# A change to a kernel

A Trainium2 kernel in Tile for eight cores. Each change is traced through the code before it is run; then its result is given, and at the end why.

## The inputs

From the reference program:

~~~python
kernel_name = 'mk_cond_resid_d2_seqx_r4_eee6aa'
~~~

The reference program's inputs, by name, type and shape, before any split over the cores:

~~~text
x: bfloat16 [8, 512, 256]
cond_8: bfloat16 [8, 8]
L0_cond_skill_gate: bfloat16 [8, 256, 1024]
L0_cond_skill_up: bfloat16 [8, 256, 1024]
L0_cond_skill_down: bfloat16 [8, 1024, 256]
L0_cond_shared_gate: bfloat16 [256, 1024]
L0_cond_shared_up: bfloat16 [256, 1024]
L0_cond_shared_down: bfloat16 [1024, 256]
L1_cond_W_base: bfloat16 [256, 256]
L1_cond_b_base: bfloat16 [256]
L1_cond_As: bfloat16 [8, 16, 256]
L1_cond_Bs: bfloat16 [8, 256, 16]
~~~

## The kernel

This version passes the check below.

~~~python
import concourse.bass as bass
import concourse.tile as tile
from concourse import mybir
from concourse.libnrt import (
    PhysicalAddress,
    get_dma_mask_from_physical,
    logical_to_physical_core_id,
)
BF16 = mybir.dt.bfloat16
F32 = mybir.dt.float32
U32 = mybir.dt.uint32
ACT = mybir.ActivationFunctionType
ALU = mybir.AluOpType
ENG = mybir.EngineType
P = 128
T = 512
H = 256
I = 1024
NI = I // P
CHUNKS = [(0, 128, 4), (128, 128, 4), (256, 112, 4), (368, 96, 4), (464, 48, 8)]
def input_shard_spec():
    mesh = ("core_a", "core_b", "hbm")
    return {"x": (mesh, None, None), "cond_8": (mesh, None)}
def body(nc, tc, cp, wp, pp, osb, ins):
    x, cond = ins["x"], ins["cond_8"]
    sk = [ins["L0_cond_skill_gate"], ins["L0_cond_skill_up"], ins["L0_cond_skill_down"]]
    sh = [ins["L0_cond_shared_gate"], ins["L0_cond_shared_up"], ins["L0_cond_shared_down"]]
    w_base, b_base = ins["L1_cond_W_base"], ins["L1_cond_b_base"]
    As, Bs = ins["L1_cond_As"], ins["L1_cond_Bs"]
    xn = [cp.tile([P, 2, H], BF16, name=f"xn{h}") for h in range(2)]
    xv = x[0].rearrange("(h q p) c -> h p q c", p=P, q=2)
    sw = [
        cp.tile([P, 2, I], BF16, name="swg"),
        cp.tile([P, 2, I], BF16, name="swu"),
        cp.tile([P, NI, H], BF16, name="swd"),
    ]
    condb = cp.tile([P, 8], BF16, name="condb")
    sv = [sh[j].rearrange("(k p) i -> p k i", p=P) for j in range(2)]
    sv.append(sh[2].rearrange("(k p) h -> p k h", p=P))
    def load_s(j, a, b):
        if j < 2:
            nc.sync.dma_start(out=sw[j][:, :, a * P : b * P], in_=sv[j][:, :, a * P : b * P])
        else:
            nc.sync.dma_start(out=sw[j][:, a:b, :], in_=sv[j][:, a:b, :])
    nc.sync.dma_start(out=xn[0][:], in_=xv[0])
    load_s(0, 0, 2)
    load_s(1, 0, 2)
    nc.sync.dma_start(out=xn[1][:], in_=xv[1])
    load_s(0, 2, 8)
    load_s(1, 2, 8)
    load_s(2, 0, 2)
    nc.sync.dma_start(out=condb[:], in_=cond[0:1, :].to_broadcast([P, 8]))
    load_s(2, 2, 4)
    load_s(2, 4, 8)
    warm = cp.tile([P, T], BF16, name="warm")
    nc.vector.memset(warm[:], 0.0)
    tiny = cp.tile([P, 1], BF16, name="tiny")
    nc.scalar.activation(out=tiny[:], in_=warm[:, 0:1], func=ACT.Gelu_apprx_tanh)
    ident = cp.tile([P, P], BF16, name="ident")
    nc.gpsimd.memset(ident[:], 0.0)
    nc.gpsimd.affine_select(
        out=ident[:], in_=ident[:], compare_op=ALU.not_equal, fill=1.0,
        base=0, pattern=[[-1, P]], channel_multiplier=1,
    )
    ones = cp.tile([1, P], BF16, name="ones")
    nc.gpsimd.memset(ones[:], 1.0)
    wb = cp.tile([P, 2, H], BF16, name="wb")
    asb = cp.tile([P, H], BF16, name="asb")
    bsb = cp.tile([P, 2, 8, 16], BF16, name="bsb")
    bb = cp.tile([P, H], BF16, name="bb")
    wer = cp.tile([P, 1], BF16, name="wer")
    wps = pp.tile([P, T], F32, name="wps", tag="g")
    def warm_up(n):
        nc.tensor.matmul(wps[:, 0:n], warm[:, 0:P], warm[:, 0:n], start=True, stop=True)
    for n in (512, 512, 512, 512):
        warm_up(n)
    xT = cp.tile([P, 2, T], BF16, name="xT")
    def transpose_x(q):
        src = xn[q // 2][:, q % 2, :]
        tp = [pp.tile([P, P], BF16, name="tp", tag="misc" if ct else "y") for ct in range(2)]
        for ct in range(2):
            nc.tensor.transpose(tp[ct][:], src[:, ct * P : ct * P + P], ident[:])
        nc.vector.tensor_copy(xT[:, 0, q * P : q * P + P], tp[0][:])
        nc.scalar.activation(out=xT[:, 1, q * P : q * P + P], in_=tp[1][:], func=ACT.Copy)
    cf = cp.tile([P, 8], F32, name="cf")
    mx = cp.tile([P, 8], F32, name="mx")
    mi = cp.tile([P, 8], U32, name="mi")
    dif = cp.tile([P, 2], F32, name="dif")
    we = cp.tile([P, 2], F32, name="we")
    def router():
        nc.vector.tensor_copy(cf[:], condb[:])
        nc.vector.max(out=mx[:], in_=cf[:])
        nc.vector.max_index(out=mi[:], in_max=mx[:], in_values=cf[:])
        nc.vector.tensor_tensor(out=dif[:, 0:1], in0=mx[:, 0:1], in1=mx[:, 1:2], op=ALU.subtract)
        nc.vector.tensor_tensor(out=dif[:, 1:2], in0=mx[:, 1:2], in1=mx[:, 0:1], op=ALU.subtract)
    def weights_of_experts():
        nc.scalar.activation(out=we[:], in_=dif[:], func=ACT.Tanh, scale=0.5)
        nc.vector.tensor_scalar(out=we[:], in0=we[:], scalar1=0.5, scalar2=0.5, op0=ALU.mult, op1=ALU.add)
    def misc_loads():
        nc.sync.dma_start(out=wb[:], in_=w_base.rearrange("(k p) c -> p k c", p=P))
        nc.sync.dma_start(out=asb[:], in_=As.rearrange("e r c -> (e r) c"))
        nc.sync.dma_start(out=bb[:], in_=b_base.rearrange("(a o) -> a o", a=1).to_broadcast([P, H]))
        nc.sync.dma_start(
            out=wer[:], in_=cond.rearrange("a (e o) -> (a e) o", o=1).to_broadcast([8, 16])
        )
        for ot in range(2):
            nc.sync.dma_start(
                out=bsb[:, ot, :, :], in_=Bs[:, ot * P : ot * P + P, :].rearrange("e o r -> o e r")
            )
    ew = []
    def load_experts():
        for e in range(2):
            ev = nc.sync.value_load(mi[0:1, e : e + 1], min_val=0, max_val=7)
            tiles = [
                cp.tile([P, 2, I], BF16, name=f"ewg{e}"),
                cp.tile([P, 2, I], BF16, name=f"ewu{e}"),
                cp.tile([P, NI, H], BF16, name=f"ewd{e}"),
            ]
            for j in range(3):
                nc.sync.dma_start(
                    out=tiles[j][:],
                    in_=sk[j][bass.ds(ev, 1), :, :].rearrange("o (k p) i -> p (o k) i", p=P),
                )
            ew.append(tiles)
            if e == 0:
                misc_loads()
    TS = CHUNKS[-1][0]
    x1a = cp.tile([P, 2, TS], F32, name="x1a")
    hs = cp.tile([P, NI, T], BF16, name="hs")
    def mm2(dst, w, it, a, b):
        for k in range(2):
            nc.tensor.matmul(
                dst, w[:, k, it * P : it * P + P], xT[:, k, a:b],
                start=(k == 0), stop=(k == 1), skip_group_check=True,
            )
    def act_mul(g, u, hh):
        ga = wp.tile(list(g.shape), BF16, name="ga", tag="ga")
        nc.scalar.activation(out=ga[:], in_=g[:], func=ACT.Gelu_apprx_tanh)
        nc.vector.tensor_tensor(out=hh, in0=u[:], in1=ga[:], op=ALU.mult)
    def gu(wg, wu, its, t0, tn, scal, split=1):
        g = pp.tile([P, len(its), tn], F32, name="g", tag="g")
        u = pp.tile([P, len(its), tn], F32, name="u", tag="u")
        for n, it in enumerate(its):
            mm2(g[:, n, :], wg, it, t0, t0 + tn)
        for n, it in enumerate(its):
            mm2(u[:, n, :], wu, it, t0, t0 + tn)
        ga = wp.tile(list(g.shape), BF16, name="ga", tag="ga")
        nc.scalar.activation(out=ga[:], in_=g[:], func=ACT.Gelu_apprx_tanh)
        m = len(its) // split
        hh = [wp.tile([P, m, tn], BF16, name="hh", tag=f"hh{s}") for s in range(split)]
        for s in range(split):
            nc.vector.scalar_tensor_tensor(
                out=hh[s][:], in0=u[:, s * m : s * m + m, :], scalar=scal,
                in1=ga[:, s * m : s * m + m, :], op0=ALU.mult, op1=ALU.mult,
            )
        return lambda n: hh[n // m][:, n % m, :]
    def down(wd, its, rhs, dst, first, last, ht_major=False, own_bank=False, start_at=None):
        order = [(n, ht) for n in range(len(its)) for ht in range(2)]
        if ht_major:
            order.sort(key=lambda a: a[1])
        for n, ht in order:
            it = its[n]
            nc.tensor.matmul(
                dst(ht), wd[:, it, ht * P : ht * P + P], rhs(n),
                start=(first and n == 0 and (own_bank or ht == 0)) or (n, ht) == start_at,
                stop=(last and n == len(its) - 1),
                skip_group_check=True,
            )
    msb = cp.tile([P, 2, H], BF16, name="msb")
    bsT = cp.tile([P, H], BF16, name="bsT")
    def prep_a():
        wsc = cp.tile([P, 1], F32, name="wsc")
        nc.vector.tensor_scalar(out=wsc[:], in0=wer[:], scalar1=2.0, scalar2=None, op0=ALU.mult)
        tp = pp.tile([P, H], BF16, name="tpb", tag="y")
        for ot in range(2):
            nc.tensor.transpose(
                tp[:, ot * P : ot * P + P], bsb[:, ot, :, :].rearrange("p e r -> p (e r)"), ident[:]
            )
        nc.vector.tensor_scalar(out=bsT[:], in0=tp[:], scalar1=wsc[:, 0:1], scalar2=None, op0=ALU.mult)
    def prep_b():
        for ct in range(2):
            mp = pp.tile([P, H], F32, name="mp", tag="y")
            nc.tensor.matmul(mp[:], asb[:, ct * P : ct * P + P], bsT[:], start=True, stop=False,
                             skip_group_check=True)
            for ot in range(2):
                nc.tensor.matmul(
                    mp[:, ot * P : ot * P + P], wb[:, ot, ct * P : ct * P + P], ident[:],
                    start=False, stop=(ot == 1), skip_group_check=True,
                )
            o = (1 - ct) * P
            d = ct * P
            nc.vector.tensor_copy(msb[:, ct, o : o + P], mp[:, o : o + P])
            nc.vector.tensor_tensor(
                out=msb[:, ct, d : d + P], in0=mp[:, d : d + P], in1=ident[:], op=ALU.add
            )
    fins = []
    def final(k, t0, tn, y):
        x1 = wp.tile([P, 2, tn], BF16, name="x1", tag="x1")
        nc.vector.tensor_tensor(out=x1[:], in0=y[:], in1=x1a[:, :, t0 : t0 + tn], op=ALU.add)
        def pe():
            fo = pp.tile([P, H], F32, name="fo", tag="misc")
            for ct in range(2):
                nc.tensor.matmul(
                    fo[:tn, :], x1[:, ct, :], msb[:, ct, :], start=(ct == 0), stop=(ct == 1)
                )
            nc.vector.tensor_tensor(out=osb[k][:tn, :], in0=fo[:tn, :], in1=bb[:tn, :], op=ALU.add)
        fins.append(pe)
    pend = []
    def push(fn, depth=1):
        pend.append(fn)
        while len(pend) > depth:
            pend.pop(0)()
    transpose_x(0)
    transpose_x(1)
    g01 = [pp.tile([P, T], F32, name="g", tag="g") for _ in range(2)]
    u01 = [pp.tile([P, T], F32, name="u", tag="u") for _ in range(2)]
    for q in range(2):
        for it in range(2):
            mm2(g01[it][:, q * P : q * P + P], sw[0], it, q * P, q * P + P)
    mm2(u01[0][:, 0:256], sw[1], 0, 0, 256)
    transpose_x(2)
    transpose_x(3)
    mm2(u01[1][:, 0:256], sw[1], 1, 0, 256)
    for it in range(2):
        mm2(g01[it][:, 256:512], sw[0], it, 256, 512)
        mm2(u01[it][:, 256:512], sw[1], it, 256, 512)
        act_mul(g01[it], u01[it], hs[:, it, :])
    router()
    load_experts()
    yacc = [pp.tile([P, TS], F32, name=f"yacc{ht}", tag="y") for ht in range(2)]
    for it in range(NI):
        if it > 1:
            g = pp.tile([P, T], F32, name="g", tag="misc" if it == 2 else "g")
            u = pp.tile([P, T], F32, name="u", tag="misc" if it == 2 else "u")
            mm2(g[:], sw[0], it, 0, T)
            mm2(u[:], sw[1], it, 0, T)
            act_mul(g, u, hs[:, it, :])
        if it == 2:
            weights_of_experts()
        def dn(it=it):
            down(sw[2], [it], lambda n: hs[:, it, 0:TS], lambda ht: yacc[ht][:], it == 0, it == NI - 1,
                 own_bank=True)
            if it == NI - 1:
                for ht in range(2):
                    nc.vector.tensor_tensor(
                        out=x1a[:, ht, :], in0=yacc[ht][:], in1=xT[:, ht, 0:TS], op=ALU.add
                    )
        push(dn, 2 if it < 6 else 1)
    def filler(a, b):
        down(sw[2], list(range(a, b)), lambda n: hs[:, a + n, TS:T], lambda ht: yl[ht][:], False, False)
    n = 0
    nk = len(CHUNKS)
    for k, (t0, tn, per) in enumerate(CHUNKS):
        lastc = k == nk - 1
        if lastc:
            yl = [pp.tile([P, tn], F32, name=f"yl{ht}", tag="y") for ht in range(2)]
            y = None
        else:
            y = pp.tile([P, 2, tn], F32, name="y", tag="misc" if k in (0, 3) else "y")
        for e in range(2):
            for i0 in range(0, NI, per):
                its = list(range(i0, i0 + per))
                first, end = e == 0 and i0 == 0, e == 1 and i0 + per == NI
                hh = gu(ew[e][0], ew[e][1], its, t0, tn, we[:, e : e + 1],
                        split=1)
                n += 1
                if lastc and end:
                    fins.pop(0)()
                def dn(e=e, its=its, hh=hh, y=y, k=k, t0=t0, tn=tn, end=end, first=first, lastc=lastc):
                    if lastc and first:
                        nc.tensor.matmul(yl[1][:], ident[:], xT[:, 1, t0 : t0 + tn],
                                         start=True, stop=False, skip_group_check=True)
                    down(ew[e][2], its, hh,
                         (lambda ht: yl[ht][:]) if lastc else (lambda ht: y[:, ht, :]),
                         first and not lastc, end, ht_major=lastc and end,
                         start_at=(0, 0) if lastc and first else None)
                    if end and not lastc:
                        final(k, t0, tn, y)
                push(dn)
                if n == 2:
                    prep_a()
                if n == 3:
                    prep_b()
                if fins and not lastc and i0 > 0:
                    fins.pop(0)()
    t0, tn, _ = CHUNKS[-1]
    filler(0, NI)
    pend.pop(0)()
    x1 = [wp.tile([P, tn], BF16, name=f"x1l{ht}", tag=f"x1l{ht}") for ht in range(2)]
    nc.vector.tensor_tensor(out=x1[0][:], in0=yl[0][:], in1=xT[:, 0, t0 : t0 + tn], op=ALU.add)
    nc.scalar.activation(out=x1[1][:], in_=yl[1][:], func=ACT.Copy)
    fo = [pp.tile([P, P], F32, name=f"fol{o}", tag="misc") for o in range(2)]
    for o in range(2):
        nc.tensor.matmul(fo[o][:tn, :], ones[:, 0:tn], bb[0:1, o * P : o * P + P], start=True, stop=False,
                         skip_group_check=True)
    for ct in range(2):
        for o in range(2):
            nc.tensor.matmul(
                fo[o][:tn, :], x1[ct][:], msb[:, ct, o * P : o * P + P],
                start=False, stop=(ct == 1), skip_group_check=True,
            )
    nc.vector.tensor_copy(osb[nk - 1][:tn, 0:P], fo[0][:tn, :])
    nc.scalar.activation(out=osb[nk - 1][:tn, P:H], in_=fo[1][:tn, :], func=ACT.Copy)
def kernel(tc, ins, outs):
    nc = tc.nc
    out = outs[0]
    with (
        tc.tile_pool(name="const", bufs=1) as cp,
        tc.tile_pool(name="work", bufs=3) as wp,
        tc.tile_pool(name="ps", bufs=2, space=bass.MemoryType.PSUM) as pp,
    ):
        recv = cp.tile([P, 8, len(CHUNKS), H], BF16, name="recv")
        osb = [cp.tile([P, H], BF16, name=f"osb{k}") for k in range(len(CHUNKS))]
        with tc.collective(
            replica_groups=[list(range(8))], shared_outs=[recv[:]], sems=len(CHUNKS)
        ) as cc:
            with tc.manual_schedule(engines={ENG.PE, ENG.DVE, ENG.Activation}):
                body(nc, tc, cp, wp, pp, osb, ins)
            for arm in tc.SwitchCoreId([ENG.Pool, ENG.SP], n=512):
                node = arm.node_id_4
                rank = arm.logical % 8
                base = arm.logical - rank
                if rank != 0:
                    dst = PhysicalAddress.from_phys(logical_to_physical_core_id(base, node & 1), node_id=node)
                    mask = get_dma_mask_from_physical(arm.pa.phys, dst.phys)
                    for k, (t0, tn, _) in enumerate(CHUNKS):
                        cc.remote_dma(
                            recv[:tn, rank, k, :], osb[k][:tn, :], remote_sem=cc.sems[k],
                            pid=dst.pnc, routing_id=dst.rid, dma_engine_mask=mask,
                        )
                else:
                    tot = 0
                    cc.wait_entry_barrier(synchronizes=[recv[:]])
                    dst = logical_to_physical_core_id(base, node & 1)
                    for r in range(1, 8):
                        src = logical_to_physical_core_id(base + r, node & 1)
                        tot += bin(get_dma_mask_from_physical(src, dst)).count("1")
                    for k, (t0, tn, _) in enumerate(CHUNKS):
                        nc.sync.dma_start(out=out[0, t0 : t0 + tn, :], in_=osb[k][:tn, :])
                        cc.wait_inc(cc.sems[k], tot, acquire=[recv[:, :, k, :]])
                        nc.sync.dma_start(
                            out=out[1:8, t0 : t0 + tn, :].rearrange("b t c -> t b c"),
                            in_=recv[:tn, 1:8, k, :],
                        )
~~~

## The check

Each version is built for the chip and then run in the instruction-level simulator with its race detector on. The run must end, and the outputs must be finite and agree with the reference within bounds. A version can fail by a data race, a semaphore race, a deadlock, NaN or inf, wrong values, a read of memory that it has not written, or a refusal by the build. The simulator fills memory that was never written with NaN and refuses most reads of bytes that still belong to an earlier tile. Tile gives a tile its slot at its first write; tiles of one tag take their slots in the order in which the code first writes them, while other ready work may be reordered; a deadlock over slots is found when the kernel is built.

## Change 1, to the kernel above

~~~diff
--- before.py
+++ after.py
@@ -17,7 +17,7 @@
 H = 256
 I = 1024
 NI = I // P
-CHUNKS = [(0, 128, 4), (128, 128, 4), (256, 112, 4), (368, 96, 4), (464, 48, 8)]
+CHUNKS = [(0, 128, 4), (128, 128, 4), (256, 128, 4), (384, 80, 4), (464, 48, 8)]
 def input_shard_spec():
     mesh = ("core_a", "core_b", "hbm")
     return {"x": (mesh, None, None), "cond_8": (mesh, None)}
@@ -265,6 +265,7 @@
                         split=1)
                 n += 1
                 if lastc and end:
+                    filler(0, 2)
                     fins.pop(0)()
                 def dn(e=e, its=its, hh=hh, y=y, k=k, t0=t0, tn=tn, end=end, first=first, lastc=lastc):
                     if lastc and first:
@@ -284,7 +285,7 @@
                 if fins and not lastc and i0 > 0:
                     fins.pop(0)()
     t0, tn, _ = CHUNKS[-1]
-    filler(0, NI)
+    filler(2, NI)
     pend.pop(0)()
     x1 = [wp.tile([P, tn], BF16, name=f"x1l{ht}", tag=f"x1l{ht}") for ht in range(2)]
     nc.vector.tensor_tensor(out=x1[0][:], in0=yl[0][:], in1=xT[:, 0, t0 : t0 + tn], op=ALU.add)
~~~

### Trace

1. The diff, hunk by hunk.
   - `CHUNKS`: the third chunk grows from 112 to 128 tokens and the fourth becomes (384, 80). This touches the widths of g, u, `y`, `x1`, `osb`, `recv` rows and the DMA row ranges.
   - In the last chunk's `end` branch, `filler(0, 2)` is added before `fins.pop(0)()`. It touches `yl[0]`, `yl[1]` (tag "y"), `sw[2]` and `hs`.
   - After the loop, `filler(0, NI)` becomes `filler(2, NI)`, on the same tiles.

2. Do the new chunks cover the tokens? 0+128=128, +128=256, +128=384, +80=464, +48=512, so they do. `TS = CHUNKS[-1][0]` stays 464, so `x1a`, `yacc` and the filler's columns `TS:T` keep their widths.

3. Does any tile outgrow a bank or a partition limit? For k=2, g is 4 × 128 × 4 = 2048 bytes, exactly one bank, as in chunks 0 and 1. `y` is 2 × 128 × 4 = 1024 bytes. For k=3, g is 4 × 80 × 4 = 1280 bytes. `fo[:tn, :]` and `osb[k][:tn, :]` reach 128 rows, within P. `ga` and `hh` need 1024 bytes, already the largest use of those tags. Fits.

4. Do sender and receiver agree? Both loops unpack `t0, tn` from the one `CHUNKS`, and the send `recv[:tn, rank, k, :]` matches the read `recv[:tn, 1:8, k, :]`. The list still has five entries, so `sems=len(CHUNKS)` and `tot` per chunk are unaffected.

5. Are the filler's operands available? `yl` is bound in the k=4 branch before either call. `hs` was filled by `act_mul` for all eight values of it, and its `dn` calls were popped through the same `pend` list. `sw[2]` is loaded. `filler(0, 2)` and `filler(2, NI)` together name 0..7 once each. Index coverage is complete.

6. Can "y" slots block? The later users of the tag are tpb, mp, mp, y1, y2, yl0, yl1. The last reader of y2 is `final`, run when chunk 3's first push pops chunk 2's last `dn`; that is long before chunk 4. The first write of `yl` now comes slightly earlier, still after those reads. No slot cycle appears.

7. Which matmul starts the `yl` groups? Only the deferred `dn` of k=4, e=0: `nc.tensor.matmul(yl[1][:], ident[:], ... start=True` and `start_at=(0, 0) if lastc and first` for `yl[0]`. The filler passes `False, False`, so none of its matmuls starts.

8. When does that `dn` run? With `per` = 8, each expert has one trip. At e=0, `push(dn)` leaves pend = [dn e0], having popped chunk 3's last. At e=1, `gu` is emitted, then the branch `if lastc and end:` emits `filler(0, 2)`; only then does `push(dn)` pop dn e0. The Tensor queue, held in written order by `manual_schedule`, therefore carries: gu e1, filler its 0 and 1 into both `yl`, the k=3 `fo` matmuls, then dn e0.

9. What remains of those filler products? The Trainium skill's PSUM page says `first_mm` clears the bits of the whole bank over its quadrants, then overwrites the output. The identity matmul overwrites all 48 columns of `yl[1]`; the (0, 0) matmul overwrites all 48 of `yl[0]`. Both span 128 partitions. Shared-expert slices it=0 and 1 are erased. Later `filler(2, NI)` adds only six of eight slices.

10. Do the early filler matmuls do other harm? They accumulate wherever bits remain set. y1 and y2 set columns 0..255 of their banks, so columns 0..47 hold an old partial sum that is added to. If the simulator counts this add as a read of an earlier tile's bytes, it stops there. Otherwise the junk is overwritten in step 9 and stays finite.

11. Does anything restore the loss? dn e1 adds expert 1 only, and `x1[0]` and `x1[1]` read `yl` directly. Tokens 464..511 lose a quarter of the shared-expert sum on every schedule.

12. Weighing: the chunk resizing closes cleanly. The moved filler precedes its own group's start, so its contribution is lost with certainty. The forecast is finite wrong values; a refusal at the stale accumulation is the main alternative.

Verdict before the run: it gives wrong values (chance of passing: 3 in 100).

### Result

The version read memory that it had not written, or went out of bounds.

~~~text
concourse.bass_interp.WorkerFailure: Worker process crashed during simulation: 1 (exit code 1), 2 (exit code 1), 3 (exit code 1), 4 (exit code 1), 5 (exit code 1), 6 (exit code 1), 7 (exit code 1), 8 (exit code 1)
Worker 1 raised RuntimeError: Attempt to read data for psum tensor yl0_844 (id: 70) accessed memory that's potentially conflicting with
- y_463 (line 259, id: 40)
(The other workers' errors are in this exception's `raised`, and on stderr.)
~~~

## Trying a fix

Steps 8 and 10 found it: `filler(0, 2)` adds into `yl0_844` before the pending expert-0 `dn` starts it, so the add reads bytes of `y_463`, from line 259. Popping that `dn` first also cures step 9's erasure, for both `yl` tiles.

~~~diff
--- before.py
+++ after.py
@@ -266,4 +266,5 @@
                 n += 1
                 if lastc and end:
+                    pend.pop(0)()
                     filler(0, 2)
                     fins.pop(0)()
~~~

The expert-0 `dn` now starts both `yl` groups before any filler adds to them, and slices 0 to 7 each enter once. `push(dn)` then leaves only expert 1's `dn`, which the last `pend.pop(0)()` takes. The new order puts chunk 3's `fo` behind that `dn` and filler, but neither waits for `fo`. The resized chunks are a small risk. Chance of passing: 93 in 100.

The patched version passed the check.

The patched version passed, so with `dn` popped first the early filler and the resized `CHUNKS` work together in this check; none of the three hunks was run alone, nor was the patched version run on a chip. The patch is a cure. It gives up having the filler and chunk 3's `fo` ahead of expert 0's `dn`. A `filler(0, 2)` placed behind the last `push(dn)` would also follow the starts; that was not tried.

## Why change 1 failed

By the Trainium skill's PSUM page, a matmul without `first_mm` adds where the bit is set, and a later `first_mm` matmul clears the bits of its bank and overwrites its output. So a group's start has to be issued before all its adds.

Before the change the only filler call stood behind the loop, after `push(dn)` had popped the starting `dn`.

On a chip, not run, the failing order would lose shared slices 0 and 1 for tokens 464..511.

The trace in hindsight. Step 12 went wrong in its ranking, on a point that step 10 left open. Step 10 had the reported event, but wrote "If the simulator counts this add as a read of an earlier tile's bytes, it stops there" and left that open.

The statement of the check had pointed to it: the simulator "refuses most reads of bytes that still belong to an earlier tile". An accumulate where the bit is set needs the old value, so it is such a read. It also comes before the overwrite of step 9, since step 8 places the filler ahead of the e=0 `dn`. The stop therefore precedes any comparison of outputs.

The lost slices of steps 9 and 11 are a true second effect of the same order, never reached in the failing run. The patched version does not have it: the starts in the e=0 `dn` are issued before both filler calls.

To carry over. When accumulating matmuls move earlier, find the matmul that starts their bank and check that it is still issued first. If it is not, and the slot's previous tile left the bits set, the first add reads that tile, and this check stops there before any wrong value is compared.
